# A change to a kernel

A Trainium2 kernel in raw Bass. Each change is traced through the code before it is run; then its result is given, and at the end why.

## The inputs

The reference program's inputs, by name, type and shape:

~~~text
L0_attn_x: float32 [4, 512, 256]
L0_attn_w_qa: float32 [256, 192]
L0_attn_q_norm_w: float32 [192]
L0_attn_w_qb: float32 [192, 3072]
L0_attn_w_kva: float32 [256, 128]
L0_attn_kv_norm_w: float32 [64]
L0_attn_w_kvb: float32 [64, 4096]
L0_attn_w_o: float32 [2048, 256]
L0_ffn_gate_w: float32 [64, 256]
L0_ffn_experts_w1: float32 [64, 176, 256]
L0_ffn_experts_w2: float32 [64, 256, 176]
L0_ffn_shared_gate_up: float32 [704, 256]
L0_ffn_shared_down: float32 [256, 352]
L1_attn_in_proj_w: float32 [1160, 256]
L1_attn_conv_w: float32 [512, 1, 4]
L1_attn_conv_b: float32 [512]
L1_attn_out_proj_w: float32 [256, 512]
L1_attn_A_log: float32 [8]
L1_attn_D_skip: float32 [512]
L1_attn_dt_bias: float32 [8]
L1_ffn_gate_w: float32 [704, 256]
L1_ffn_up_w: float32 [704, 256]
L1_ffn_down_w: float32 [256, 704]
L1_ffn_gate_s: float32 [704]
L1_ffn_up_s: float32 [704]
L1_ffn_down_s: float32 [256]
~~~

## The kernel

This version passes the check below. Parts that the changes do not touch are left out, as marked.

~~~python
import math
from contextlib import ExitStack
import numpy as np
import concourse.bass as bass
from concourse import mybir
F32 = mybir.dt.float32
BF16 = mybir.dt.bfloat16
ALU = mybir.AluOpType
ACT = mybir.ActivationFunctionType
AX = mybir.AxisListType
P = 128
BATCH, SEQ, DIM = 4, 512, 256
TOKENS = BATCH * SEQ
TILES = TOKENS // P
TB = SEQ // P
# ... lines 16 to 21 left out
GROUPS = HEADS // HG
# ... lines 23 to 45 left out
def build(nc, a, out):
    ctx = ExitStack()
    with ctx:
# ... lines 49 to 158 left out
        before, e = carve(scratch, e, (TB + 1, EXPERTS))
# ... lines 160 to 215 left out
        loads = {k: sem(f"load_{k}") for k in ("first", "x", "tables", "prep", "w_o", "ffn0", "mamba", "ffn1", "out")}
# ... lines 217 to 225 left out
        def issue_loads(sp):
            tokens = a["x"].rearrange("(t p) c -> p t c", p=P)
            load(sp, "first", x[:, 0:TB, :], tokens[:, 0:TB, :])
            load(sp, "first", tables[:, 0:4 * P], a["tables"][:, 0:4 * P])
            load(sp, "first", w_a[:], a["w_a"])
            load(sp, "first", qn1[:], a["q_norm"].rearrange("(p o) -> p o", o=1)[0:P])
            load(sp, "first", qn2[:], a["q_norm"].rearrange("(p o) -> p o", o=1)[P:QL])
            load(sp, "first", kvn[:], a["kv_norm"].rearrange("(p o) -> p o", o=1))
# ... lines 234 to 242 left out
            for c, (lo, n) in enumerate(SH_CHUNKS):
# ... lines 244 to 263 left out
        total_loads = {"first": 96, "x": 16, "tables": 48, "prep": 32, "w_o": 16, "ffn0": 80, "mamba": 112, "ffn1": 112}
# ... lines 265 to 324 left out
        def prep_values(pe):
# ... lines 326 to 328 left out
            for m, at in enumerate(VO_BANKS):
# ... lines 330 to 341 left out
        def prep_values_out(act):
            for m, at in enumerate(VO_BANKS):
# ... lines 344 to 346 left out
        A = {k: sem(f"a_{k}") for k in
             ("proj", "sq", "ms", "root", "inv", "cq", "kr", "rope_a", "kv", "vt", "v",
              "q", "qs", "rope_p", "rope_pa", "rope_v", "rope_va", "qt", "qte",
              "s", "max", "exp", "rr", "norm", "pt", "pte", "pv", "ote", "y", "res")}
        NU = HG * TB
# ... lines 352 to 364 left out
        def turns_before(g, i):
            b, hg = g // GROUPS, g % GROUPS
            return first_turns(b) + 2 + TB * (hg - 1) + i
        def prob_at(i):
            return (prob01[:, 0], prob01[:, 1:3], prob2, prob3)[i]
        def att_tensor(pe):
            def project(b):
                need(pe, A["exp"], NU * GROUPS * b)
# ... lines 373 to 396 left out
            def q_product(g, i, at):
                hg = g % GROUPS
                w1 = wqe1[:, hg * HG:(hg + 1) * HG, :].rearrange("p h c -> p (h c)")
                w2 = wqe2[:, hg * HG:(hg + 1) * HG, :].rearrange("p h c -> p (h c)")
# ... lines 401 to 431 left out
            def scores(g, u):
                i, h = u // HG, u % HG
                n = (i + 1) * P
                need(pe, A["exp"], NU * g + u - 3)
# ... lines 436 to 467 left out
            def slot(g, at, with_next):
                first, final = g % GROUPS == 0, at >= NU
# ... lines 470 to 491 left out
                elif u < 0 and not first:
# ... lines 493 to 495 left out
                elif at + NU in VALUES_AT and not first:
# ... lines 497 to 521 left out
            loaded(pe, "first")
# ... lines 523 to 543 left out
            for b in range(BATCH):
                more = b + 1 < BATCH
                for hg in range(GROUPS):
                    for at in range(NU):
                        slot(b * GROUPS + hg, at, hg + 1 < GROUPS)
# ... lines 549 to 566 left out
        def att_scalar(act):
# ... lines 568 to 595 left out
            def exps(g, u):
# ... lines 597 to 599 left out
                nc.scalar.activation(prob[:, u % 4, 0:(i + 1) * P], bank[SCORE[u % 4]][:, 0:(i + 1) * P], ACT.Exp,
                                     bias=negmax[:, u:u + 1], scale=1.0,
                                     accum_out=rowsum[:, u:u + 1]).then_inc(A["exp"], 1)
            def take_values(g, n):
# ... lines 604 to 607 left out
                hg = g % GROUPS
                for i in tiles:
                    c = 2 * P * (i - tiles[0])
                    last = nc.scalar.copy(OT[:, 2 * hg:2 * hg + 2, i * P:(i + 1) * P],
# ... lines 612 to 645 left out
            for b in range(BATCH):
                more = b + 1 < BATCH
                for hg in range(GROUPS):
                    for at in range(NU):
                        slot(b * GROUPS + hg, at, hg + 1 < GROUPS)
# ... lines 651 to 660 left out
        def att_vector(dve, route):
# ... lines 662 to 689 left out
            def first_ropes(b):
                for n, i in enumerate((1, 3)):
# ... lines 692 to 701 left out
            def route_slot(c, hg, at):
                if hg == 0 and at == 10:
                    route.top(c, 6)
                if hg == 0 and at == 11:
                    route.relative(c)
                if hg == 0 and at == 12:
                    route.select(c, (0, 1))
                if hg == 0 and at == 13:
                    route.select(c, (2, 3))
                if hg == 0 and at == 14:
                    route.chosen(c)
                if hg == 1 and at == 8:
                    route.running(c, 6, (0, 1))
                if hg == 1 and at == 9:
                    route.running(c, 6, (2, 3))
                if hg == 1 and at == 10:
                    route.ranks(c, 6)
                if hg == 1 and at == 11:
                    route.upper(c)
                if hg == 1 and at == 12:
                    route.downward(c)
                if hg == 1 and at == 13:
                    route.nearest(c)
                if hg == 1 and at == 14:
# ... lines 726 to 728 left out
                if hg == 1 and at == 15:
                    route.shares(c)
                if hg == 2 and at == 8:
                    route.portions(c)
                if hg >= 2 and at in (10, 12, 14):
                    route.weigh(c, 3 * (hg - 2) + (at - 10) // 2)
# ... lines 735 to 739 left out
            def inverse_sum(g, u):
                dve.wait_ge(A["exp"], NU * g + u + 1)
# ... lines 742 to 758 left out
            def slot(g, at):
                first = g % GROUPS == 0
# ... lines 761 to 769 left out
                elif u < 0 and not first:
# ... lines 771 to 773 left out
                elif at == 0 and not first:
                    normalize(g - 1, NU - 1)
            def row(b):
                for hg in range(GROUPS):
                    g = b * GROUPS + hg
                    for at in range(NU):
                        if at == 0 and hg:
                            inverse_sum(g - 1, NU - 1)
                        slot(g, at)
                        if b:
                            route_slot(b - 1, hg, at)
                for at in range(NU, NU + LAG):
                    slot(b * GROUPS + GROUPS - 1, at)
            loaded(dve, "first")
            for i in range(TB):
                norm_stats(dve, N0[0], 0, i)
            norm_variance(dve, N0[0], 0)
            norm_apply(dve, N0[0], 0, xn[:, 0:TB, :])
            norm_evacuate(dve, nc.vector.tensor_copy, N0[0], 0, 1, row="row_v")
            loaded(dve, "x")
            for b in range(1, BATCH):
                for i in range(TB):
                    norm_stats(dve, N0[b], b, i)
                norm_variance(dve, N0[b], b)
            for b in range(1, BATCH):
                norm_apply(dve, N0[b], b, xn[:, TB * b:TB * (b + 1), :])
            norm_evacuate(dve, nc.vector.tensor_copy, N0[1], 1, 1, row="row_v")
            norm_evacuate(dve, nc.vector.tensor_copy, N0[2], 2, 1, row="row_v")
            inverse(0, 0)
            loaded(dve, "tables")
            rope_keys(0)
            latents(0, 0)
            inverse(0, 1)
            latents(0, 1)
            first_ropes(0)
            for b in range(BATCH):
                more = b + 1 < BATCH
                row(b)
                if more:
                    rope_keys(b + 1)
                    inverse(b + 1, 0)
                residual(b, 0)
                if more:
                    inverse(b + 1, 1)
                    latents(b + 1, 0)
                stats_of(b, 0)
                residual(b, 1)
                if more:
                    latents(b + 1, 1)
                stats_of(b, 1)
                residual(b, 2)
                stats_of(b, 2)
                residual(b, 3)
                stats_of(b, 3)
                norm_variance(dve, N1, b)
                need(dve, M["sent"], 16 * TB * TOPK * b)
                norm_apply(dve, N1, b, xn1)
                if more:
                    first_ropes(b + 1)
        def rope(api, eng, i, parts_done, n_parts, done, tmp):
            q = qs[:, i, :].rearrange("p (h c) -> p h c", h=HG)
            ta = tmp[:, 0, :].rearrange("p (h c) -> p h c", h=HG)
            tb = tmp[:, 1, :].rearrange("p (h c) -> p h c", h=HG)
            half = DR // 2
            c = cosq[:, i, :].unsqueeze(1).to_broadcast([P, HG, DR])
            s1 = sinq[:, i, 0:half].unsqueeze(1).to_broadcast([P, HG, half])
            s2 = sinq[:, i, half:DR].unsqueeze(1).to_broadcast([P, HG, half])
            api.tensor_tensor(ta, q[:, :, KVL:QE], c, ALU.mult).then_inc(parts_done, 1)
            api.tensor_tensor(tb[:, :, 0:half], q[:, :, KVL + half:QE], s1, ALU.mult).then_inc(parts_done, 1)
            api.tensor_tensor(tb[:, :, half:DR], q[:, :, KVL:KVL + half], s2, ALU.mult).then_inc(parts_done, 1)
            eng.wait_ge(parts_done, n_parts)
            api.tensor_tensor(q[:, :, KVL:QE], ta, tb, ALU.add).then_inc(done, 1)
        def att_pool(pool):
            nc.gpsimd.memset(wqe2[QL2:P], 0.0).then_inc(consts, 1)
            nc.gpsimd.memset(cq2[QL2:P], 0.0).then_inc(consts, 1)
            n = 0
            def turn(g, i):
                nonlocal n
                pool.wait_ge(A["qs"], TB * g + i + 1)
                need(pool, A["rope_p"], n)
                rope(nc.gpsimd, pool, i, A["rope_pa"], 3 * n + 3, A["rope_p"], qtmp)
                n += 1
            for b in range(BATCH):
                for i in (0, 2):
                    turn(GROUPS * b, i)
# ... lines 859 to 874 stand in the diff
             ("sent", "tr", "trc", "up", "hid", "down", "ey", "back", "used",
              "sgate", "sup", "ssil", "shid", "sdown", "sacc")}
        ZERO_PARTS = 4
        zeroed = [sem(f"m_zeroed{h}") for h in range(2)]
        MCREDIT = ("tr", "trc", "up", "hid", "down", "ey")
        loaded_rows = [sem(f"m_rows{j}") for j in range(ROW_SLOTS)]
        stored = [sem(f"m_stored{p}") for p in range(2)]
        loaded_pair = [sem(f"m_pair{q}") for q in range(PAIRS)]
        gathered = [sem(f"m_gath{j}") for j in range(RING)]
        FIRM = TOPK - 2
        EARLY = (0, 0, 1, 1)
        gathered_early = [sem(f"m_early{j}") for j in range(2)]
        gathered_late = [sem(f"m_late{j}") for j in range(2)]
        ROUND = 12582912.0
        def route_logits(pe, c, at):
            pe.wait_ge(N1.done["row"], KC * (c + 1))
            for i in range(TB):
                t = TB * c + i
                for k in range(KC):
                    last = nc.tensor.matmul(bank[at][:, i * EXPERTS:(i + 1) * EXPERTS], xnT[:, k, t * P:(t + 1) * P],
                                            gateT[:, k, :], start=(k == 0), stop=(k == KC - 1))
            last.then_inc(R["lg"], 1)
        def route_counts(pe, c, at):
            pe.wait_ge(R["mask"], c + 1)
            chosen = mask.rearrange("p t e -> p (t e)")
            nc.tensor.matmul(bank[at][:, 0:TB * EXPERTS], le, chosen, start=True, stop=True)
            nc.tensor.matmul(bank[at][:, TB * EXPERTS:], ones[:], chosen, start=True, stop=True)\
                .then_inc(R["count"], 1)
        def route_exp(act, c):
            act.wait_ge(R["sub"], c + 1)
            nc.scalar.activation(comb, comb, ACT.Exp).then_inc(R["exp"], 1)
        class Route:
            def __init__(self, dve):
                self.dve = dve
                self.steps = 0
            def step(self, ins):
                self.steps += 1
                ins.then_inc(R["step"], 1)
                self.dve.wait_ge(R["step"], self.steps)
            def begin(self):
                self.step(nc.vector.memset(before[:, 0, :], 0.0))
            def top(self, c, at):
                self.step(nc.vector.memset(lgs[:, :, EXPERTS:EXPERTS + 2], -LOW))
                self.dve.wait_ge(R["lg"], c + 1)
                nc.vector.tensor_copy(lgs[:, :, 0:EXPERTS], bank[at][:, 0:TB * EXPERTS]
                                      .rearrange("p (t e) -> p t e", t=TB)).then_inc(R["lgs"], 1)
                self.dve.wait_ge(R["lgs"], c + 1)
                for i in range(TB):
                    last = nc.vector.max(top8[:, i, :], lgs[:, i, 0:EXPERTS])
                self.step(last)
            def relative(self, c):
                nc.vector.tensor_tensor(comb, lgs[:, :, 0:EXPERTS], top8[:, :, 0:1].to_broadcast([P, TB, EXPERTS]),
                                        ALU.subtract).then_inc(R["sub"], 1)
                self.dve.wait_ge(R["sub"], c + 1)
                self.step(nc.vector.memset(top8[:, :, TOPK:8], -LOW))
            def select(self, c, tiles):
                for i in tiles:
                    last = nc.vector.match_replace(taken_pad[:, i, :], top8[:, i, :], lgs[:, i, :], LOW)
                self.step(last)
            def chosen(self, c):
                nc.vector.tensor_scalar(mask, taken_pad[:, :, 0:EXPERTS], 0.9 * LOW, None, ALU.is_lt)\
                    .then_inc(R["mask"], 1)
                self.dve.wait_ge(R["mask"], c + 1)
            def running(self, c, at, tiles):
                if tiles[0] == 0:
                    self.dve.wait_ge(R["count"], c + 1)
                    if c:
                        self.step(nc.vector.tensor_copy(before[:, 0, :], before[:, TB, :]))
                for i in tiles:
                    n = (TB + i) * EXPERTS
                    self.step(nc.vector.tensor_tensor(before[:, i + 1, :], before[:, i, :], bank[at][:, n:n + EXPERTS],
                                                      ALU.add))
            def ranks(self, c, at):
                nc.vector.tensor_tensor(key, before[:, 0:TB, :], bank[at][:, 0:TB * EXPERTS]
                                        .rearrange("p (t e) -> p t e", t=TB), ALU.add).then_inc(R["ranked"], 1)
                self.dve.wait_ge(R["ranked"], c + 1)
            def upper(self, c):
                self.step(nc.vector.tensor_scalar(taken, key, 1.0 * SPAN, 1.0 * UPPER, ALU.is_gt, ALU.mult))
                self.step(nc.vector.tensor_tensor(key, key, taken, ALU.add))
            def downward(self, c):
# ... lines 955 to 966 left out
            def shares(self, c):
                self.dve.wait_ge(R["exp"], c + 1)
# ... lines 969 to 1036 left out
        def send(c, n):
            t, k = TB * c + n // TOPK, n % TOPK
            nc.gpsimd.indirect_dma_start(
                sent[:, :], bass.IndirectOffsetOnAxis(ap=slots[:, t, k:k + 1], axis=0),
                xn1[:, n // TOPK, :], None).then_inc(M["sent"], 16)
# ... lines 1042 to 1252 left out
        def shared_up(pe, b, chunks):
            if b == 0 and chunks[0] == 0:
                pe.wait_ge(A["exp"], NU * GROUPS * BATCH)
# ... lines 1256 to 1268 left out
        def shared_down(pe, b):
# ... lines 1270 to 1272 left out
            for i in range(TB):
# ... lines 1274 to 1277 left out
                for c, (lo, w) in enumerate(SH_CHUNKS):
# ... lines 1279 to 1318 left out
        def scale_down(pool):
            for c, (lo, w) in enumerate(FF_CHUNKS):
# ... lines 1321 to 1373 left out
        def ff_down(pe, f, i, at, ahead):
# ... lines 1375 to 1378 left out
            for c, (lo, w) in enumerate(FF_CHUNKS):
# ... lines 1380 to 1400 left out
        def ssm_tensor(pe):
# ... lines 1402 to 1445 left out
            def sums(b):
                pe.wait_ge(S["adt"], b + 1)
                pe.wait_ge(S["xd1"], TB * b + 2)
                for m, w in enumerate((le, gt, ones[:])):
# ... lines 1450 to 1851 left out
        def _(sp):
# ... lines 1853 to 1855 left out
            for h, first in enumerate((0, UPPER + SPAN)):
                half = sent[first:first + UPPER, :].rearrange("(q r) c -> q (r c)", q=P)
# ... lines 1858 to 1861 left out
                sp.dma_start(sent[first + UPPER:first + UPPER + SPAN, :].rearrange("(q r) c -> q (r c)", q=P)
# ... lines 1863 to 1875 left out
        def _(pool):
# ... lines 1877 to 1882 left out
            loaded(pool, "first")
# ... lines 1884 to 1889 left out
            for n in range(TB * TOPK):
                send(BATCH - 1, n)
# ... lines 1892 to 2068 left out
~~~

## The check

Each version is built for the chip and then run in the instruction-level simulator with its race detector on. The run must end, and the outputs must be finite and agree with the reference within bounds. A version can fail by a data race, a semaphore race, a deadlock, NaN or inf, wrong values, a read of memory that it has not written, or a refusal by the build. The simulator fills memory that was never written with NaN and refuses most reads of bytes that still belong to an earlier tile.

## Change 1, to the kernel above

~~~diff
--- before.py
+++ after.py
@@ -859,16 +859,17 @@
                 for hg in range(1, GROUPS):
                     for i in range(TB):
                         turn(GROUPS * b + hg, i)
-                        if b and hg == GROUPS - 1:
-                            if i == 0:
+                        if b and hg >= GROUPS - 2:
+                            if hg == GROUPS - 2 and i == 0:
                                 send_ready(pool, b - 1)
-                            send(b - 1, 2 * i)
-                            send(b - 1, 2 * i + 1)
+                            first = 2 * TB * (hg - GROUPS + 2) + 2 * i
+                            send(b - 1, first)
+                            send(b - 1, first + 1)
                 if b:
                     g = GROUPS * b + GROUPS - 1
-                    for u in range(NU):
-                        pool.wait_ge(A["exp"], NU * g + u + 1)
-                        send(b - 1, 2 * TB + u)
+                    for u in range(2 * TB):
+                        pool.wait_ge(A["exp"], NU * g + NU - 2 * TB + u + 1)
+                        send(b - 1, 4 * TB + u)
         R = {k: sem(f"r_{k}") for k in
              ("lg", "lgs", "step", "sub", "exp", "mask", "count", "ranked", "slots", "ends", "row", "trips")}
         M = {k: sem(f"m_{k}") for k in
~~~

### Trace

1. The diff, hunk by hunk.
- The in-turn condition goes from `hg == GROUPS - 1` to `hg >= GROUPS - 2`. Pool turns of two groups now carry sends.
- `send_ready(pool, b - 1)` moves from the first turn of group index GROUPS-1 to the first turn of GROUPS-2.
- Send indices become `first = 2 * TB * (hg - GROUPS + 2) + 2 * i` and `first + 1`. They touch `slots`, `xn1`, `sent` and M["sent"].
- The tail loop shrinks from NU to 2*TB trips, with wait A["exp"] >= NU*g + NU - 2*TB + u + 1 and index 4*TB + u.

2. Constants. TB = 512/128 = 4. Route slots run to `at == 15`, so NU = 16 and HG = 4. The old sends number 2*4 + 16 = 24, and the final loop sends TB*TOPK, so TOPK = 6. `route.weigh(c, 3 * (hg - 2) + (at - 10) // 2)` covers 0..5 for hg = 2 and 3, which matches six experts per token and implies GROUPS = 4.

3. Coverage of the sends. At hg = 2, first = 0, 2, 4, 6, giving n = 0..7. At hg = 3, first = 8 + 2i, giving n = 8..15. The tail gives n = 16 + u for u = 0..7, so 16..23. Each of 0..23 appears once. `send` maps n = 23 to tile 23//6 = 3, k = 5, inside `xn1` and `slots`. M["sent"] still gains 16*24 = 384 per batch. `need(dve, M["sent"], 16 * TB * TOPK * b)` therefore counts the same total before `norm_apply` rewrites `xn1`. The full total of all outstanding sends is what is waited for, so partial DMA increments from mixed sends cannot satisfy it early.

4. Tail wait values. For b = 1, g = 7: 112 + 16 - 8 + u + 1 = 121 at u = 0 and 128 at u = 7. The old loop ended at 112 + 15 + 1 = 128 as well. These exps belong to the last group, whose turns all precede the tail on Pool. That wait only paces, and it is reachable.

5. Is the source in `xn1` ready at the earlier place? `norm_apply(dve, N1, b, xn1)` for batch b-1 stands after `row(b - 1)` on VectorE. The routing in row b consumes logits made from those normalized rows (`pe.wait_ge(N1.done["row"], KC * (c + 1))`), and slot numbers derive from the logits. A wait on finished slots therefore covers `xn1`. The body of `send_ready` is left out; its name and the R["slots"] semaphore make slots for chunk c the thing it must cover, since `send` reads `slots[:, t, k:k + 1]`.

6. When are those slots made? VectorE walks `row(b)`: for each hg and each `at`, `slot(g, at)` and then `route_slot(b - 1, hg, at)`. At hg = 1: `running` at 8 and 9, `ranks` at 10, `upper` at 11, `downward` at 12, `nearest` at 13, and a left-out action at 14. The slot numbers need ranks and the nearest-side choice, so they cannot be complete before hg = 1, at = 13, and likely come at 14.

7. When does Pool reach the new `send_ready`? Of the hg = 2 turns, only `turn(GROUPS*b + 2, 0)` stands before it. That turn ropes the queries of the group after hg = 1. On PE the loop passes `with_next = hg + 1 < GROUPS` to each slot, so the queries of the next group are prepared while the present group's 16 slots run. Turn (hg 2, i 0) falls inside the hg = 1 slots. Pool then stops in `send_ready` until VectorE has passed hg = 1, at = 13 or 14. Turns (hg 2, i = 1, 2, 3) come after it on the same in-order stream.

8. Does VectorE's progress to that slot depend on those withheld turns? `inverse_sum(g, u)` has `dve.wait_ge(A["exp"], NU * g + u + 1)`. The row calls `inverse_sum(g - 1, NU - 1)` at at = 0, so u trails `at` by one. Reaching at = 14 for g = 5 takes about exp >= 80 + 13 + 1 = 94. ScalarE gives that exp only after PE issues the scores of u = 13 in group 5. PE is one program-order stream, and its slots before u = 13 also hold the next group's query work.

9. Where does PE consume the rope of tile 1 of group 6? Its threshold comes from `turns_before(g, i) = first_turns(b) + 2 + TB * (hg - 1) + i`. The exact slot of each transpose is in left-out lines. Four tiles share 16 slots, and `with_next` is the only printed marker of next-group query work. Finishing tile 3 within the group puts tile 1 around the first half to middle, well before slot 13. Under that placement PE waits for A["rope_p"] of tile 1; Pool waits in `send_ready` for VectorE at slot 13 or 14; VectorE waits for exp 94; ScalarE waits for PE's scores. The ring closes, on every schedule, first at b = 1.

10. Did the older placement have this ring? There `send_ready` followed turn (hg 3, i 0), which runs during the hg = 2 slots. Slots were finished at hg = 1, at = 14, before that region, so Pool's wait needed nothing from its own later turns. The change moves the wait one group earlier while the routing schedule on VectorE stays put, which removes that slack.

11. Remaining places. The sends at hg = 3 lie after slots are done. Writes to `sent` follow `send_ready` as before; whether the zeroing is covered lies in the left-out body, which still precedes the first send. The indirect DMA keeps its issuing engine and its operands, so no new legality question arises. Row indices in a batch remain the same set, so uniqueness is unaffected.

12. Weighing. Counts, indices and data readiness hold. The one serious finding is the early blocking wait on Pool ahead of turns i = 1..3 of hg = 2, against slot numbers produced only late in hg = 1. The uncertain part is the unprinted PE slot of the tile 1 transpose; if it lay beyond slot 14 the version would merely stall. The spread of four tiles over one group makes the deadlock the likelier forecast.

Verdict before the run: it deadlocks (chance of passing: 27 in 100).

### Result

The version deadlocked.

~~~text
DeadlockException: Deadlock detected!
simulate(): machine quiescent with 6 timeline(s) still parked — deadlock:
  Core 0: PE waits for PL, PL waits for DVE, DVE waits for PE.
  The program has branches, so an instruction said to be still to come may never run.
  Core 0: PE is stuck at I-9062 (EventSemaphore, just before kernel.py:406): a_rope_p (Sem147) is 21 and must be >= 22. PL I-686 (TensorTensor, kernel.py:845) would add 1, but comes 9 instructions after I-673, where PL is stuck; 34 more instructions would add to it.
  Core 0: PL is stuck at I-673 (EventSemaphore, just before kernel.py:1040): r_slots (Sem172) is 0 and must be >= 1. DVE I-4654 (TensorScalarPtr, kernel.py:966) would add 1, but comes 26 instructions after I-4613, where DVE is stuck; 3 more instructions would add to it.
  Core 0: DVE is stuck at I-4613 (EventSemaphore, just before kernel.py:755): a_pt (Sem158) is 88 and must be >= 89. PE I-9071 (Matmult, kernel.py:447) would add 1, but comes 8 instructions after I-9062, where PE is stuck; 167 more instructions would add to it.
  Core 0: ACT is stuck at I-2216 (TensorCopy, kernel.py:587): a_qt (Sem151) is 25 and must be >= 26. PE I-9066 (Matmult, kernel.py:406) would add 1, but comes 4 instructions after I-9062, where PE is stuck; 38 more instructions would add to it.
  Core 0: SP is stuck at I-89 (DMACopy, kernel.py:222): a_res (Sem163) is 4 and must be >= 16. DVE I-4989 (TensorTensor, kernel.py:697) would add 1, but comes 216 instructions after I-4613, where DVE is stuck; 11 more instructions would add to it.
~~~

## Trying a fix

Step 9 found this ring: PE lacks a_rope_p 22 (21 done: group 6, tile 0), PL waits for r_slots 1, DVE for a_pt 89, not step 8's exp. The repair must put every hg = 2 turn before `send_ready`, keeping those sends before hg = 3.

~~~diff
--- before.py
+++ after.py
@@ -860,8 +860,10 @@
                     for i in range(TB):
                         turn(GROUPS * b + hg, i)
-                        if b and hg >= GROUPS - 2:
-                            if hg == GROUPS - 2 and i == 0:
-                                send_ready(pool, b - 1)
-                            first = 2 * TB * (hg - GROUPS + 2) + 2 * i
+                        if b and hg == GROUPS - 2 and i == TB - 1:
+                            send_ready(pool, b - 1)
+                            for early in range(2 * TB):
+                                send(b - 1, early)
+                        if b and hg == GROUPS - 1:
+                            first = 2 * TB + 2 * i
                             send(b - 1, first)
                             send(b - 1, first + 1)
~~~

Pool now signals a_rope_p up to 24 at b = 1 before it waits for slots, so PE can finish group 5 and VectorE can reach its slot numbers. Indices 0..7, 8..15 and 16..23 still cover each send once. The remaining risk is that PE needs a group 7 rope before VectorE has finished the slots; that rope is likely wanted well into group 6, so a pass is likely. Chance of passing: 88 in 100.

The patched version passed the check.

The run confirms that the ring is gone; the patched version was not run on a chip. The patch cures the fault and keeps eight sends before the hg 3 turns, but gives up their alternation with the hg 2 turns. "every hg = 2 turn" goes beyond the message, which shows tile 1 only; whether the turns of tiles 2 and 3 must also come first rests on left-out lines. The forecast's place for group 7's rope guessed at left-out lines. Nothing printed shows another place to mend.

## Why change 1 failed

The rule comes from the message and the code: a wait on an in-order stream must not need work that depends on later instructions of that stream. Before the change, `send_ready` came after the turn of hg 3, tile 0, so all four hg 2 turns already stood ahead of it. A chip would hang too: the Trainium skill's hang page names an unsatisfiable set of semaphore waits as a cause.

The trace in hindsight. The forecast was right. Steps 7 and 9 decided it.

Step 9's link "VectorE waits for exp 94; ScalarE waits for PE's scores" is not the one that closed: DVE waits directly for PE's a_pt, and ACT waits for a_qt, outside the named ring. Step 8's 94 was an estimate from `inverse_sum`, whose calls at other slots are left out.

Steps 6 and 9 guessed where the slots finish and where PE needs tile 1. The result settles that PE needs it before DVE's r_slots increment, but not the exact slot. The pass of the patched version bears out step 10: the wait is safe once the hg 2 turns precede it.

To carry over. When a blocking wait moves earlier on an in-order engine, list the increments that engine still owes after it, and check whether the awaited producer needs any of them first, through every engine in between.
